# A change to a kernel

A Trainium2 kernel in raw Bass. Each change is traced through the code before it is run; then its result is given, and at the end why.

## The inputs

From the reference program:

~~~python
kernel_name = 'mk_perceiver_d2_seqx_r2_9aad09'
~~~

The reference program's inputs, by name, type and shape:

~~~text
x: float32 [16, 64, 512]
ctx_512: float32 [16, 1601, 256]
L0_xattn_Wq: float32 [512, 512]
L0_xattn_bq: float32 [512]
L0_xattn_Wk: float32 [256, 512]
L0_xattn_bk: float32 [512]
L0_xattn_Wv: float32 [256, 512]
L0_xattn_bv: float32 [512]
L0_xattn_Wo: float32 [512, 512]
L0_xattn_bo: float32 [512]
L0_attn_W_logA: float32 [16, 1, 32]
L0_attn_b_logA: float32 [16, 1]
L0_attn_W_XBC: float32 [16, 160, 32]
L0_attn_b_XBC: float32 [16, 160]
L0_attn_W_gate: float32 [16, 32, 32]
L0_attn_b_gate: float32 [16, 32]
L0_attn_W_out: float32 [512, 512]
L0_attn_b_out: float32 [512]
L0_ffn_router_w: float32 [16, 512]
L0_ffn_router_b: float32 [16]
L0_ffn_w1: float32 [2048, 512]
L0_ffn_b1: float32 [2048]
L0_ffn_w2: float32 [512, 2048]
L0_ffn_b2: float32 [512]
L1_xattn_Wq: float32 [512, 512]
L1_xattn_bq: float32 [512]
L1_xattn_Wk: float32 [256, 512]
L1_xattn_bk: float32 [512]
L1_xattn_Wv: float32 [256, 512]
L1_xattn_bv: float32 [512]
L1_attn_Wq: float32 [512, 64]
L1_attn_Wk: float32 [512, 64]
L1_attn_Wv: float32 [512, 512]
L1_ffn_w_gate: float32 [1536, 512]
L1_ffn_w_up: float32 [1536, 512]
L1_ffn_w_down: float32 [512, 1536]
~~~

## The kernel

This version passes the check below. Parts that the changes do not touch are left out, as marked.

~~~python
from contextlib import ExitStack
import numpy as np
import concourse.bass as bass
from concourse import mybir
F32 = mybir.dt.float32
BF16 = mybir.dt.bfloat16
ALU = mybir.AluOpType
ACT = mybir.ActivationFunctionType
AX = mybir.AxisListType.X
P = 128
B, L, D = 16, 64, 512
TOK = B * L
NT = TOK // P
KD = D // P
NK, CD = 1601, 256
KC = CD // P
H, DH = 16, D // 16
# ... lines 18 to 22 left out
QW = 401
QUARTERS = [(0, QW)] + [(QW + (QW - 1) * c, QW - 1) for c in range(3)]
NKP = 4 * QW
# ... lines 26 to 36 left out
QMAX = 32767.0
class Kit:
    def __init__(self, nc, d, out):
        self.nc, self.d, self.out = nc, d, out
        self.used = []
# ... lines 42 to 47 stand in the diff
    def sb(self, ctx, name, shape, dt=F32):
        return ctx.enter_context(self.nc.sbuf_tensor(name, shape, dt))
    def ps(self, ctx, name, shape, dt=F32):
        return ctx.enter_context(self.nc.psum_tensor(name, shape, dt))
    def sem(self, ctx, name):
        self.used.append(self.nc.alloc_semaphore(name=name))
        return self.used[-1]
    def tile_stats(self, dve, x, t, done):
        dve.wait_ge(*done)
# ... lines 57 to 65 left out
class Norm:
    def __init__(self, k, ctx, name, x, ident, banks, xT, loaded=None, xhat=None, split=None):
        self.split = split
        self.x, self.ident, self.banks, self.xT = x, ident, banks, xT
        self.loaded = loaded
        self.stats = k.sb(ctx, name + "_stats", [P, NT, 6]) if loaded else k.stats
        self.meanvar = k.sb(ctx, name + "_meanvar", [P, NT, 2])
        self.rstd = k.sb(ctx, name + "_rstd", [P, NT, 1])
        self.xhat = k.sb(ctx, name + "_xhat", [P, NT, D]) if xhat is None else xhat
        self.s_stats = k.sem(ctx, name + "_stats_done")
        self.small = k.sb(ctx, name + "_small", [P, 4, NT])
        self.s_var = k.sem(ctx, name + "_var_done")
        self.s_root = k.sem(ctx, name + "_root_done")
        self.s_hat = k.sem(ctx, name + "_xhat_done")
        self.s_low = k.sem(ctx, name + "_low_done")
        self.s_turned = k.sem(ctx, name + "_turned")
        self.s_xT = k.sem(ctx, name + "_xT_done")
    def on_vector(self, dve):
        before = NT if self.loaded else 0
# ... lines 85 to 93 left out
        dve.tensor_scalar(ve, self.meanvar[:, :, 1], EPS, None, ALU.add).then_inc(self.s_var, 1)
        dve.wait_ge(self.s_root, 1)
        dve.reciprocal(r, root).then_inc(self.s_var, 1)
        dve.wait_ge(self.s_var, 2)
        dve.tensor_tensor(u, r, r, ALU.mult).then_inc(self.s_var, 1)
        dve.wait_ge(self.s_var, 3)
        dve.tensor_tensor(u, u, ve, ALU.mult).then_inc(self.s_var, 1)
        dve.wait_ge(self.s_var, 4)
        dve.tensor_scalar(u, u, -0.5, 1.5, ALU.mult, ALU.add).then_inc(self.s_var, 1)
        dve.wait_ge(self.s_var, 5)
        dve.tensor_tensor(self.rstd[:, :, 0], r, u, ALU.mult).then_inc(self.s_var, 1)
        dve.wait_ge(self.s_var, 6)
        for t in range(NT):
            dve.tensor_scalar(self.xhat[:, t, :], self.x[:, t, :], self.meanvar[:, t, 0:1],
                              self.rstd[:, t, :], ALU.subtract, ALU.mult).then_inc(self.s_hat, 1)
    def on_tensor(self, pe):
        for t in range(NT):
            self.turn_on_tensor(pe, t)
    def turn_on_tensor(self, pe, t):
        pe.wait_ge(self.s_hat, t + 1)
        if t >= len(self.banks):
            pe.wait_ge(self.s_xT, t - len(self.banks) + 1)
        for j in range(KD):
            last = pe.transpose(self.banks[t % len(self.banks)][:, j * P:(j + 1) * P],
                                self.xhat[:, t, j * P:(j + 1) * P], self.ident[:])
        last.then_inc(self.s_turned, 1)
# ... lines 120 to 138 left out
def constants(k, ident, tri, low):
    nc = k.nc
    with ExitStack() as ctx:
        s_set = k.sem(ctx, "c_set")
# ... lines 143 to 145 left out
        def _(pool):
# ... lines 147 to 150 left out
            pool.affine_select(out=ident[:], in_=ident[:], compare_op=ALU.not_equal, fill=1.0, base=0,
                               pattern=[[-1, P]], channel_multiplier=1).then_inc(s_done, 1)
            pool.affine_select(out=tri[:], in_=tri[:], compare_op=ALU.is_ge, fill=0.0, base=0,
                               pattern=[[1, P]], channel_multiplier=-1).then_inc(s_done, 1)
            pool.wait_ge(s_done, 2)
            pool.affine_select(out=tri[:, L:P], in_=tri[:, L:P], compare_op=ALU.is_ge, fill=0.0, base=-L,
                               pattern=[[0, P - L]], channel_multiplier=1).then_inc(s_done, 1)
            pool.affine_select(out=low[:], in_=low[:], compare_op=ALU.is_ge, fill=FAR, base=0,
                               pattern=[[-1, P]], channel_multiplier=1).then_inc(s_done, 1)
            pool.wait_ge(s_done, 4)
            pool.affine_select(out=low[:, 0:L], in_=low[:, 0:L], compare_op=ALU.is_ge, fill=FAR, base=L - 1,
                               pattern=[[0, L]], channel_multiplier=-1).then_inc(s_done, 1)
            pool.wait_ge(s_done, 5)
def cross0_queries(k, ident, qT, wk, wv, bk):
    nc, d = k.nc, k.d
    with ExitStack() as ctx:
        x = k.sb(ctx, "q0_x", [P, NT, D])
        xT = k.sb(ctx, "q0_xT", [P, KD, TOK])
# ... lines 169 to 173 left out
        picks = k.sb(ctx, "q0_picks", [P, H, P], BF16)
        banks = [k.ps(ctx, f"q0_bank{n}", [P, 512]) for n in range(4)]
# ... lines 176 to 184 left out
        s_hi = k.sem(ctx, "q0_hi_done")
        s_lo = k.sem(ctx, "q0_lo_done")
        norm = Norm(k, ctx, "q0", x, ident, banks[0:2], xT,
                    lambda t: (s_x, 16) if t < NT // 2 else (s_x2, 16))
        block = ctx.enter_context(nc.Block())
        xv = d["x"].rearrange("(t p) n -> p t n", p=P)
        groups = [(m, c) for m in range(KD) for c in range(TOK // 512)]
# ... lines 192 to 205 left out
        def _(pool):
            pool.memset(picks[:], 0.0).then_inc(s_pick, 1)
            for n in range(3):
                pool.wait_ge(s_pick, n + 1)
                pool.affine_select(out=picks[:], in_=picks[:], compare_op=ALU.not_equal, fill=1.0, base=-32 * n,
                                   pattern=[[-1, H], [0, P]], channel_multiplier=1).then_inc(s_pick, 1)
        @block.vector
        def _(dve):
# ... lines 214 to 220 left out
            for n, (m, c) in enumerate(groups):
# ... lines 222 to 225 left out
                src = qf[:, n % 2, :].rearrange("p (b q) -> p b q", q=L)
# ... lines 227 to 245 left out
PROJ = []
# ... lines 247 to 254 left out
RING = 3
# ... lines 256 to 275 left out
def ring_events(b, p):
    g = RING_BASE[b] + sum(1 for s in PLANS[b][:p] for e in s if e[0] != "pv")
    groups = 0
# ... lines 279 to 287 left out
def cross0_batches(k, ident, qT, wk, wv, bk, catT, bvT, wo):
    nc, d = k.nc, k.d
    with ExitStack() as ctx:
        stage = k.sb(ctx, "x0_stage", [P, 2, KC, QW])
# ... lines 292 to 296 left out
        prob = k.sb(ctx, "x0_prob", [P, 2, NKP])
        pT = k.sb(ctx, "x0_pT", [P, 2, 2, NPT, P], BF16)
        spare = k.x[:].rearrange("p t n -> p (t n)")
# ... lines 300 to 304 left out
        zero = k.sb(ctx, "x0_zero", [P, KC])
# ... lines 306 to 432 left out
        def _(pe):
# ... lines 434 to 436 left out
            def project(n, b_next, g):
                kind, c, m = PROJ[n]
# ... lines 439 to 441 left out
                bank = ring[g % RING]
# ... lines 443 to 509 left out
        def _(act):
            def project_hi(n, par, g):
                kind, c, m = PROJ[n]
# ... lines 513 to 565 left out
        def _(dve):
# ... lines 567 to 570 left out
            def project_hi(n, par, g):
                kind, c, m = PROJ[n]
# ... lines 573 to 580 left out
            def project_lo(n, par, g):
                kind, c, m = PROJ[n]
# ... lines 583 to 608 left out
            for b, plan in enumerate(PLANS):
                for p in range(len(plan)):
# ... lines 611 to 615 left out
                    for e, g, vector in ring_events(b, p):
# ... lines 617 to 620 left out
                        elif e[0] == "out":
                            dve.wait_ge(ring_full, g + 1)
                            tok = slice(L * e[1], L * e[1] + L)
                            for n in range(4):
                                dve.tensor_scalar(catT[:, n // 2, n % 2, tok], ring[g % RING][:, L * n:L * n + L],
                                                  bvT[:, n:n + 1], None, ALU.add).then_inc((hi_done, s_cat, s_cat, ring_free)[n], 1)
                    if b < B:
                        inverse(pair)
def load_x_again(k, sp, x, s_in):
    sp.dma_start(x[:], k.d["x"].rearrange("(t p) n -> p t n", p=P)).then_inc(s_in, 16)
def cross0_output(k, x, catT, wo):
    nc, d = k.nc, k.d
    NB_O = 8
    with ExitStack() as ctx:
        bo = k.sb(ctx, "o0_bo", [P, D])
        banks = [k.ps(ctx, f"o0_bank{n}", [P, 512]) for n in range(8)]
        s_in = k.sem(ctx, "o0_in")
# ... lines 638 to 642 left out
        def _(sp):
            load_x_again(k, sp, x, s_in)
            sp.dma_start(bo[:], d["L0_xattn_bo"].partition_broadcast(P)).then_inc(s_in, 16)
            sp.wait_ge(s_in, 32)
# ... lines 647 to 656 left out
        def _(dve):
            dve.wait_ge(s_in, 32)
            for t in range(NT):
                dve.tensor_tensor(x[:, t, :], x[:, t, :], bo[:], ALU.add).then_inc(s_x, 1)
            for t in range(NT):
                dve.wait_ge(s_x, t + 1)
                dve.wait_ge(s_sum, t + 1)
                dve.tensor_tensor(x[:, t, :], x[:, t, :], banks[t % NB_O][:], ALU.add).then_inc(s_out, 1)
# ... lines 665 to 668 left out
def state_space(k, ident, tri, x):
    nc, d = k.nc, k.d
    with ExitStack() as ctx:
        xT = k.sb(ctx, "m_xT", [P, KD, TOK])
# ... lines 673 to 682 left out
        bO = k.sb(ctx, "m_bO", [P, D])
        part_rows = slice(0, 64 + H)
# ... lines 685 to 687 left out
        xn = k.sb(ctx, "m_xn", [P, NT, D])
        xb = k.sb(ctx, "m_xb", [P, 2, D])
# ... lines 690 to 696 left out
        rest = k.sb(ctx, "m_cum_rest", [P, TOK])
        middle = k.sb(ctx, "m_cum_middle", [P, TOK], BF16)
        decay = k.sb(ctx, "m_decay", [P, 2, 2, 4, P])
        dec = decay[:, 1]
# ... lines 701 to 706 stand in the diff
        s_b = k.sem(ctx, "m_b_in")
        s_p = k.sem(ctx, "m_p_full")
        s_pf = k.sem(ctx, "m_p_free")
        s_x = k.sem(ctx, "m_x_full")
# ... lines 711 to 713 left out
        s_gT = k.sem(ctx, "m_gT_done")
# ... lines 715 to 719 left out
        s_r = k.sem(ctx, "m_r_full")
# ... lines 721 to 725 left out
        s_xo = k.sem(ctx, "m_xo")
        s_out = k.sem(ctx, "m_out")
        norm = Norm(k, ctx, "m", x, ident, banks[0:2], xT)
# ... lines 729 to 732 left out
        GATE_FROM = len(steps) - 2 * KD
        def projected(t):
            return two[1 + t % 2][:].rearrange("p (b n) -> p b n", b=2)[:, :, 0:2 * XA].rearrange(
                "p b (g n) -> p b g n", g=2)
# ... lines 737 to 742 stand in the diff
            sp.dma_start(bX[:], d["L0_attn_bX"].partition_broadcast(P)).then_inc(s_w, 16)
            sp.dma_start(bA[:], d["L0_attn_bA"].partition_broadcast(P)).then_inc(s_w, 16)
            sp.dma_start(wB[:], d["L0_attn_WB"]).then_inc(s_w, 16)
            sp.dma_start(wC[:], d["L0_attn_WC"]).then_inc(s_w, 16)
# ... lines 747 to 749 left out
            sp.dma_start(bG[:], d["L0_attn_bG"]).then_inc(s_b, 16)
            sp.dma_start(bO[:], d["L0_attn_bO"].partition_broadcast(P)).then_inc(s_b, 16)
            sp.dma_start(sel3[:].rearrange("p h n -> p (h n)"), k.picks).then_inc(s_sel3, 16)
            sp.dma_start(wO[:], d["L0_attn_W_out"].rearrange("(g p) n -> p g n", p=P)).then_inc(s_b, 16)
# ... lines 754 to 759 stand in the diff
                pe.wait_ge(norm.s_xT, t + 1)
                if t >= 2:
                    pe.wait_ge(s_xb, t - 1)
                    pe.wait_ge(s_la, t - 1)
                for g in range(KD):
                    last = pe.matmul(banks[2 + 2 * (t % 2) + g // 2][:, XA * (g % 2):XA * (g % 2) + XA],
                                     xT[:, g, t * P:(t + 1) * P], wXA[:, g, :], start=True, stop=True)
                last.then_inc(s_x, 1)
            norm.turn_on_tensor(pe, 0)
            norm.turn_on_tensor(pe, 1)
            pe.wait_ge(s_w, 16 * 6)
            for t in range(NT):
                inputs(t)
                if t + 2 < NT:
                    norm.turn_on_tensor(pe, t + 2)
            def gate(n):
                if n >= 2:
                    pe.wait_ge(s_gT, n - 1)
                pe.matmul(banks[4 + n % 2], wG[:, n // 2, :], xT[:, n // 2, 512 * (n % 2):512 * (n % 2) + 512],
# ... lines 779 to 802 left out
            pe.wait_ge(s_gT, 2 * KD)
# ... lines 804 to 818 left out
            for n, (t, g) in enumerate(units):
# ... lines 820 to 828 left out
                last.then_inc(s_r, 1)
# ... lines 830 to 849 left out
        def _(act):
# ... lines 851 to 866 left out
            for n in range(len(units)):
                act.wait_ge(s_r, 2 * n + 1)
# ... lines 869 to 873 left out
        def _(dve):
            norm.on_vector(dve)
            dve.wait_ge(s_w, 16 * 6)
            for t in range(NT):
# ... lines 878 to 880 left out
                dve.tensor_tensor(xb[:, t % 2, :].rearrange("p (b g n) -> p b g n", b=2, g=2), projected(t)[:, :, :, 0:P],
                                  bX[:].rearrange("p (b g n) -> p b g n", b=2, g=2), ALU.add).then_inc(s_xb, 1)
                dve.tensor_tensor(la[:, t, :].rearrange("p (b g n) -> p b g n", b=2, g=2), projected(t)[:, :, :, P:XA],
                                  bA[:].rearrange("p (b g n) -> p b g n", b=2, g=2), ALU.add).then_inc(s_la, 1)
            dve.wait_ge(s_la, NT)
            dve.wait_ge(s_zero, 1)
# ... lines 887 to 889 left out
            dve.tensor_scalar(barred[:], tri[:].unsqueeze(1).broadcast_to([P, 4, P]), -BARRED, BARRED,
                              ALU.mult, ALU.add).then_inc(s_bar, 1)
            dve.wait_ge(s_c, 1)
            for n in range(2):
# ... lines 894 to 897 left out
                dve.tensor_tensor(rest[part_rows, c], sums, cum3[part_rows, c], ALU.subtract).then_inc(s_cumT, 1)
# ... lines 899 to 902 left out
                dve.tensor_tensor(cum3[low_, c], rest[low_, c], middle[low_, c], ALU.subtract).then_inc(s_cumT, 1)
                dve.wait_ge(s_cumT, 6 * n + 5)
                dve.tensor_scalar(minus3[part_rows, c], cum3[part_rows, c], -1.0, None, ALU.mult).then_inc(s_cumT, 1)
            dve.wait_ge(s_b, 16 * 5)
            for n in range(2 * KD):
                dve.wait_ge(s_g, n + 1)
                dve.tensor_scalar(gT[:, n // 2, 512 * (n % 2):512 * (n % 2) + 512], banks[4 + n % 2],
                                  bG[:, n // 2:n // 2 + 1], None, ALU.add).then_inc(s_gT, 1)
            for t in range(NT):
                dve.tensor_tensor(x[:, t, :], x[:, t, :], bO[:], ALU.add).then_inc(s_xo, 1)
            def gated(n):
                t, g = units[n]
                dve.wait_ge(s_y, n + 1)
                dve.tensor_tensor(yg[:, g, t * P:(t + 1) * P], banks[6 + n % 2][:, 0:P],
                                  gT[:, g, t * P:(t + 1) * P], ALU.mult).then_inc(s_yg, 1)
            def mixed(n):
                dve.wait_ge(s_dec, n + 1)
                dve.wait_ge(s_r, 2 * (n + 1))
                if n >= 2:
                    dve.wait_ge(s_y, n - 1)
                for r in range(2):
                    last = dve.tensor_tensor(mix[:, n % 2, r::2, :], dec[:, n % 2, r::2, :],
                                             banks[2 + 2 * (n % 2) + r][:, 0:2 * P].rearrange("p (a i) -> p a i", a=2),
                                             ALU.mult)
                last.then_inc(s_mix, 1)
            for n, (t, g) in enumerate(units):
# ... lines 929 to 931 left out
            for n in range(len(units) - 3, len(units)):
                gated(n)
            for t in range(NT):
                dve.wait_ge(s_xo, NT)
# ... lines 936 to 978 stand in the diff
        b1 = k.sb(ctx, "f_b1", [P, NB])
        b2 = k.sb(ctx, "f_b2", [P, D])
# ... lines 981 to 1008 stand in the diff
        s_masked = k.sem(ctx, "f_masked_done")
        s_hhi = k.sem(ctx, "f_h_hi_done")
        s_hlo = k.sem(ctx, "f_h_lo_done")
        s_y = k.sem(ctx, "f_y_full")
        s_xo = k.sem(ctx, "f_x_bias")
# ... lines 1014 to 1039 stand in the diff
                                   h[:, 0, blk, 512 * c:512 * c + 512], ALU.subtract).then_inc(s_hlo, 1)
                for i in dq.fronts(n):
                    dq.multiply_on_gpsimd(pool, i)
            for i in range(dq.EARLY, dq.count):
# ... lines 1044 to 1064 stand in the diff
            def masks(n):
                blk, c = groups[n]
                if n >= 2:
# ... lines 1068 to 1093 stand in the diff
                    pe.wait_ge(s_out, t - 1)
                for i, (hh, hw) in enumerate(TERMS):
                    for j in range(NB):
                        last = pe.matmul(banks[t % 2][:], h[:, hh, j, t * P:(t + 1) * P], w2[:, hw, j, :],
                                         start=(i == 0 and j == 0), stop=(i == 2 and j == NB - 1))
                    if i == 2:
                        last.then_inc(s_y, 1)
                    for p in dq.turns(len(groups) + 3 * t + i):
                        dq.turn_on_tensor(pe, p)
        @block.scalar
        def _(act):
            def high(n):
                blk, c = groups[n]
# ... lines 1107 to 1117 stand in the diff
                    act.wait_ge(s_masked, n - 1)
                nc.scalar.activation(act_out[:, n % 2, :], banks[3 + n % 3][:], ACT.Relu,
                                     bias=b1[:, blk:blk + 1]).then_inc(s_relu, 1)
                if n >= 1:
                    high(n - 1)
                for i in dq.turns(n - 1):
                    dq.high_on_scalar(act, i)
            high(len(groups) - 1)
            for i in range(dq.count):
                if dq.turn_at(i) >= len(groups) - 1:
                    dq.high_on_scalar(act, i)
        @block.vector
# ... lines 1130 to 1180 stand in the diff
                    dq.front_on_vector(dve, i)
            dve.wait_ge(s_xo, NT)
            for t in range(NT):
                for slot in range(len(groups) + 3 * t, len(groups) + 3 * t + 3):
                    for i in dq.turns(slot - 1):
                        dq.low_on_vector(dve, i)
                    for i in dq.fronts(slot):
                        dq.front_on_vector(dve, i)
                dve.wait_ge(s_y, t + 1)
                dve.tensor_tensor(x[:, t, :], x[:, t, :], banks[t % 2][:], ALU.add).then_inc(s_out, 1)
                k.tile_stats(dve, x, t, (s_out, t + 1))
            for i in dq.turns(len(groups) + 3 * NT - 1):
                dq.low_on_vector(dve, i)
# ... lines 1194 to 1204 left out
def cross1_queries(k, ident, x, qk, cq, cT, cT_in, cn, cn_in):
    nc, d = k.nc, k.d
    with ExitStack() as ctx:
        xT = k.sb(ctx, "yq_xT", [P, KD, TOK])
# ... lines 1209 to 1214 left out
        banks = [k.ps(ctx, f"yq_bank{n}", [P, 512]) for n in range(8)]
        wide = [banks[n] for n in (2, 3, 5)]
        s_in = k.sem(ctx, "yq_in")
# ... lines 1218 to 1223 left out
        norm = Norm(k, ctx, "yq", x, ident, banks[0:2], xT)
        block = ctx.enter_context(nc.Block())
        groups = [(m, c) for c in range(2) for m in range(KD)]
        kgroups = [(m, c) for c in range(2) for m in range(KC)]
        @block.sync
        def _(sp):
            sp.dma_start(wq[:], d["L1_xattn_Wq"].rearrange("(j p) n -> p j n", p=P)).then_inc(s_in, 16)
            sp.dma_start(wkT[:], d["L1_xattn_WkT"].rearrange("(j p) n -> p j n", p=P)).then_inc(s_in, 16)
            sp.dma_start(bq[:], d["L1_xattn_bq"]).then_inc(s_in, 16)
            sp.dma_start(bk[:], d["L1_xattn_bk"]).then_inc(s_in, 16)
            sp.dma_start(bv[:], d["L1_xattn_bv"].partition_broadcast(P)).then_inc(s_in, 16)
# ... lines 1235 to 1241 left out
            sp.wait_ge(s_in, 80)
        @block.tensor
        def _(pe):
            norm.on_tensor(pe)
            pe.wait_ge(s_in, 80)
# ... lines 1247 to 1287 left out
def cross1_batches(k, ident, x, qk, cq, cT, cT_in, cn, cn_in):
    nc, d = k.nc, k.d
    with ExitStack() as ctx:
        qs = k.sb(ctx, "y_qs", [P, 2, KC, P])
        cqs = k.sb(ctx, "y_cqs", [P, 2])
        prob = k.sb(ctx, "y_prob", [P, 2, NK])
# ... lines 1294 to 1297 left out
        stat = k.sb(ctx, "y_stat", [P, 2, 4])
# ... lines 1299 to 1308 left out
        s_e = k.sem(ctx, "y_exp_done")
# ... lines 1310 to 1320 left out
        def _(sp):
            def load(u, par, ready):
# ... lines 1323 to 1327 left out
                for s in () if one else range(2):
                    src = ctxT[:, bass.ds(2 * u + s, 1)].rearrange("p a j n -> p (a j) n")
# ... lines 1330 to 1334 left out
                for s in () if one else range(2):
                    src = ctxN[:, bass.ds(2 * u + s, 1)].rearrange("p a n -> p (a n)")
# ... lines 1337 to 1465 left out
def self1(k, ident, low, x, wug, wd, w_in):
    nc, d = k.nc, k.d
    with ExitStack() as ctx:
        xT = k.sb(ctx, "s_xT", [P, KD, TOK])
# ... lines 1470 to 1472 left out
        v = k.sb(ctx, "s_v", [P, NT, D])
        sc = k.sb(ctx, "s_sc", [P, NT, P])
        prob = k.sb(ctx, "s_prob", [P, NT, P])
        pT = k.sb(ctx, "s_pT", [P, NT, P])
        stat = k.sb(ctx, "s_stat", [P, 4, NT])
        banks = [k.ps(ctx, f"s_bank{n}", [P, 512]) for n in range(8)]
        s_in = k.sem(ctx, "s_in")
        s_q = k.sem(ctx, "s_q_full")
        s_qc = k.sem(ctx, "s_q_done")
        s_v = k.sem(ctx, "s_v_full")
# ... lines 1483 to 1487 left out
        s_e = k.sem(ctx, "s_exp_done")
        s_t = k.sem(ctx, "s_turned")
        s_tc = k.sem(ctx, "s_turned_done")
        s_r = k.sem(ctx, "s_inv_done")
        s_o = k.sem(ctx, "s_o_full")
        s_x = k.sem(ctx, "s_x_done")
        norm = Norm(k, ctx, "sn", x, ident, banks[0:2], xT)
# ... lines 1495 to 1505 left out
        def _(pe):
# ... lines 1507 to 1514 left out
            def values(t):
# ... lines 1516 to 1520 left out
                last.then_inc(s_v, 1)
# ... lines 1522 to 1533 left out
            for t in range(NT):
                pe.wait_ge(s_e, t + 1)
# ... lines 1536 to 1544 left out
        def _(act):
            norm.on_scalar(nc, act)
            for t in range(NT):
                act.wait_ge(s_v, t + 1)
                nc.scalar.copy(v[:, t, :], banks[t % 2][:]).then_inc(s_vc, 1)
            act.wait_ge(s_b, 1)
            for t in range(NT):
                nc.scalar.activation(prob[:, t, :], sc[:, t, :], ACT.Exp, bias=stat[:, 1, t:t + 1],
                                     scale=float(DQ) ** -0.5, accum_out=stat[:, 2, t:t + 1]).then_inc(s_e, 1)
        @block.vector
        def _(dve):
# ... lines 1556 to 1560 left out
            for t in range(NT):
                dve.tensor_tensor(sc[:, t, :], banks[6 + t // 4][:, P * (t % 4):P * (t % 4) + P], low[:],
                                  ALU.add).then_inc(s_sc, 1)
            dve.wait_ge(s_sc, NT)
            dve.tensor_reduce(stat[:, 0, :], sc[:], AX, ALU.max).then_inc(s_m, 1)
            dve.wait_ge(s_m, 1)
            dve.tensor_scalar(stat[:, 1, :], stat[:, 0, :], -float(DQ) ** -0.5, None, ALU.mult).then_inc(s_b, 1)
# ... lines 1568 to 1571 left out
            dve.wait_ge(s_e, NT)
            dve.reciprocal(stat[:, 3, :], stat[:, 2, :]).then_inc(s_r, 1)
            dve.wait_ge(s_r, 1)
            for t in range(NT):
                dve.wait_ge(s_o, t + 1)
                dve.scalar_tensor_tensor(x[:, t, :], banks[2 + t % 4][:], stat[:, 3, t:t + 1], x[:, t, :],
                                         ALU.mult, ALU.add).then_inc(s_x, 1)
                k.tile_stats(dve, x, t, (s_x, t + 1))
NF = 1536
MF = NF // P
QB = 32
WCOLS = NF * D // P
# ... lines 1584 to 1593 stand in the diff
        self.s_in = [k.sem(ctx, f"w_in{n}") for n in range(self.SLOTS)]
        self.s_unit = k.sem(ctx, "w_units")
        self.s_back = k.sem(ctx, "w_scaled")
        self.s_turn = k.sem(ctx, "w_turned")
        self.s_hi = k.sem(ctx, "w_high")
        self.s_lo = k.sem(ctx, "w_low")
        self.s_out = [k.sem(ctx, f"w_out{n}") for n in range(self.PARTS)]
        self.pieces = []
        for n, name in enumerate(self.MATRICES):
            src = k.d[name].rearrange("(o p) c -> p o c", p=P)
            for a in range(MF):
                j, og = (a // (MF // 4), a % (MF // 4)) if n < 2 else (a, 0)
                c0 = (j * NF if n < 2 else 512 * j) + 512 * og
                self.pieces.append((src[:, 4 * og:4 * og + 4, P * j:P * j + P], k.scratch[name][:, :, c0:c0 + 512]))
        self.count = len(self.pieces)
    def front_at(self, i):
        return self.FIRST + 2 * i if i < self.EARLY else 32 + i - self.EARLY
    def turn_at(self, i):
        return min(self.front_at(i) + 4, 33) if i < self.EARLY else self.front_at(i) + 1
# ... lines 1613 to 1615 left out
        return [i for i in range(self.count) if self.turn_at(i) == slot]
    def on_sync(self, sp):
        def load(i):
            if i >= self.SLOTS:
# ... lines 1620 to 1626 stand in the diff
            if i + self.SLOTS < self.count:
                load(i + self.SLOTS)
            sp.wait_ge(self.s_lo, i + 1)
            sp.dma_start(self.pieces[i][1], self.parts[:, i % self.PARTS]).then_inc(self.s_out[i % self.PARTS], 16)
        for n in range(self.PARTS):
            sp.wait_ge(self.s_out[n], 16 * (self.count // self.PARTS))
    def front_on_vector(self, dve, i):
# ... lines 1634 to 1636 left out
        dve.wait_ge(self.s_in[i % self.SLOTS], 16 * (i // self.SLOTS + 1))
        if i >= self.SLOTS:
            dve.wait_ge(self.s_back, i - self.SLOTS + 1)
        dve.tensor_reduce(s, blocks, AX, ALU.max, apply_absolute_value=True).then_inc(self.s_unit, 1)
        dve.wait_ge(self.s_unit, 6 * i + 1)
        dve.tensor_scalar(s, s, 1.0 / 7.0, 1e-12, ALU.mult, ALU.max).then_inc(self.s_unit, 1)
        dve.wait_ge(self.s_unit, 6 * i + 2)
        dve.reciprocal(inv, s).then_inc(self.s_unit, 1)
        dve.wait_ge(self.s_unit, 6 * i + 3)
        dve.tensor_tensor(blocks, blocks, inv.unsqueeze(2).broadcast_to([P, 512 // QB, QB]),
                          ALU.mult).then_inc(self.s_unit, 1)
        dve.wait_ge(self.s_unit, 6 * i + 4)
        dve.tensor_scalar(w, w, ROUND, None, ALU.add).then_inc(self.s_unit, 1)
        dve.wait_ge(self.s_unit, 6 * i + 5)
        dve.tensor_scalar(w, w, ROUND, 7.0, ALU.subtract, ALU.min).then_inc(self.s_unit, 1)
    def multiply_on_gpsimd(self, pool, i):
        blocks = self.w[:, i % self.SLOTS, :].rearrange("p (b n) -> p b n", n=QB)
        pool.wait_ge(self.s_unit, 6 * i + 6)
        pool.tensor_tensor(blocks, blocks, self.scale[:, i % self.SLOTS, 0].unsqueeze(2).broadcast_to([P, 512 // QB, QB]),
                           ALU.mult).then_inc(self.s_back, 1)
    def turn_on_tensor(self, pe, i):
        pe.wait_ge(self.s_back, i + 1)
        if i:
            pe.wait_ge(self.s_lo, i)
        for a in range(4):
            last = pe.transpose(self.bank[:, P * a:P * a + P], self.w[:, i % self.SLOTS, P * a:P * a + P], self.ident[:])
        last.then_inc(self.s_turn, 1)
    def high_on_scalar(self, act, i):
        act.wait_ge(self.s_turn, i + 1)
        if i >= self.PARTS:
            act.wait_ge(self.s_out[i % self.PARTS], 16 * (i // self.PARTS))
        self.nc.scalar.copy(self.parts[:, i % self.PARTS, 0, :], self.bank[:]).then_inc(self.s_hi, 1)
    def low_on_vector(self, dve, i):
        dve.wait_ge(self.s_hi, i + 1)
        dve.tensor_tensor(self.parts[:, i % self.PARTS, 1, :], self.bank[:], self.parts[:, i % self.PARTS, 0, :],
                          ALU.subtract).then_inc(self.s_lo, 1)
def quant_ffn(k, ident, x, wug, wd, s_w):
    nc, d = k.nc, k.d
    with ExitStack() as ctx:
# ... lines 1676 to 1689 left out
        banks = [k.ps(ctx, f"g_bank{n}", [P, 512]) for n in range(8)]
# ... lines 1691 to 1720 left out
        norm = Norm(k, ctx, "g", x, ident, banks, None, xhat=xhat)
        block = ctx.enter_context(nc.Block())
        groups = [(1, m + a, c) for m in range(0, MF, 2) for c in range(2) for a in range(2)]
# ... lines 1724 to 1784 left out
        def _(act):
# ... lines 1786 to 1793 left out
            def hidden(n):
                w, m, c = groups[n]
                act.wait_ge(s_ug, n + 1)
                nc.scalar.mul((up, gate)[w][:, m, 512 * c:512 * c + 512], banks[2 + n % NB_G][:],
                              unit[:, 0, 0:1]).then_inc(s_ugc, 1)
# ... lines 1799 to 1961 left out
        ident = k.sb(ctx, "ident", [P, P])
# ... lines 1963 to 2006 left out
    ctx = i["ctx_512"]
# ... lines 2008 to 2050 left out
~~~

## The check

Each version is built for the chip and then run in the instruction-level simulator with its race detector on. The run must end, and the outputs must be finite and agree with the reference within bounds. A version can fail by a data race, a semaphore race, a deadlock, NaN or inf, wrong values, a read of memory that it has not written, or a refusal by the build. The simulator fills memory that was never written with NaN and refuses most reads of bytes that still belong to an earlier tile. The race detector takes semaphore waits and drains, with what follows from them, as order. Queue order serves between TensorE's matmuls and transposes, except in the row-tile case below; on another engine it does not order a compute instruction's write after an earlier compute instruction's read, whatever the distance. It also counts as data races, when nothing orders them, two engines on one PSUM bank and 32-partition quadrant, reads included; two matmuls from different row tiles of one tiling mode into one bank and quadrant; and two Pool instructions in which different Q7 cores both read or both write the same 16 partitions, the cores being counted from each operand's start partition. A wait on an engine's compute instruction covers its earlier compute instructions. Most reads of SBUF or PSUM bytes last written under another tensor's name are refused, padding included.

## Change 1, to the kernel above

~~~diff
--- before.py
+++ after.py
@@ -42,6 +42,8 @@
         self.stats = None
         self.x = None
         self.picks = nc.dram_tensor("head_picks", (P, H * P), BF16, kind="Internal").ap()
+        self.w1 = nc.dram_tensor("ffn_w1_parts", (4, P, 2, KD, 512), BF16, kind="Internal").ap()
+        self.w2 = nc.dram_tensor("ffn_w2_parts", (P, 2, NB, D), BF16, kind="Internal").ap()
         self.queries = nc.dram_tensor("q_rows", (B, P // 4, 4 * 2 * KD * L), BF16, kind="Internal").ap()
         self.scratch = {n: nc.dram_tensor(f"parts_{n}", (P, 2, WCOLS), BF16, kind="Internal").ap()
                         for n in Dequant.MATRICES}
@@ -701,6 +703,14 @@
         mix = k.sb(ctx, "m_mix", [P, 2, 4, P])
         two = [k.ps(ctx, f"m_banks{n}", [P, 1024]) for n in range(4)]
         banks = [two[n // 2][:, 512 * (n % 2):512 * (n % 2) + 512] for n in range(8)]
+        spare = xT[:].rearrange("p j n -> p (j n)")
+        fw = spare[:, 0:2048].rearrange("p (u n) -> p u n", u=2)
+        fw_parts = spare[:, 2048:4096].bitcast(BF16).rearrange("p (u h n) -> p u h n", u=2, h=2)
+        zero = k.sb(ctx, "m_zero_col", [P, 1])
+        s_fw = [k.sem(ctx, f"m_fw_in{n}") for n in range(2)]
+        s_fhi = k.sem(ctx, "m_fw_high")
+        s_flo = k.sem(ctx, "m_fw_low")
+        s_fout = [k.sem(ctx, f"m_fw_out{n}") for n in range(2)]
         s_zero = k.sem(ctx, "m_zero")
         s_sel3 = k.sem(ctx, "m_sel3_in")
         s_w = k.sem(ctx, "m_w_in")
@@ -737,6 +747,17 @@
         @block.gpsimd
         def _(pool):
             pool.memset(la3[:], 0.0).then_inc(s_zero, 1)
+            pool.memset(zero[:], 0.0).then_inc(s_zero, 1)
+            pool.wait_ge(s_zero, 2)
+            pool.wait_ge(s_xo, NT)
+            for i in range(16):
+                u = i % 2
+                pool.wait_ge(s_fw[u], 16 * (i // 2 + 1))
+                if i >= 2:
+                    pool.wait_ge(s_fout[u], 32 * (i // 2))
+                pool.tensor_tensor(fw_parts[:, u, 0], fw[:, u], zero[:].broadcast_to([P, 1024]), ALU.add).then_inc(s_fhi, 1)
+                pool.wait_ge(s_fhi, i + 1)
+                pool.tensor_tensor(fw_parts[:, u, 1], fw[:, u], fw_parts[:, u, 0], ALU.subtract).then_inc(s_flo, 1)
         @block.sync
         def _(sp):
             sp.dma_start(wXA[:], d["L0_attn_WXA"]).then_inc(s_w, 16)
@@ -754,6 +775,31 @@
             sp.wait_ge(s_w, 16 * 6)
             sp.wait_ge(s_b, 16 * 5)
             sp.wait_ge(s_sel3, 16)
+            def load_part(i):
+                if i >= 2:
+                    sp.wait_ge(s_flo, i - 1)
+                if i < 8:
+                    src = d["L0_ffn_w1"].rearrange("(j p) n -> p j n", p=P)[:, i // 2, 1024 * (i % 2):1024 * (i % 2) + 1024]
+                    sp.dma_start(fw[:, i % 2], src).then_inc(s_fw[i % 2], 16)
+                else:
+                    src = d["L0_ffn_w2"].rearrange("(j p) n -> p j n", p=P)[:, 2 * (i - 8):2 * (i - 8) + 2, :]
+                    sp.dma_start(fw[:, i % 2].rearrange("p (j n) -> p j n", j=2), src).then_inc(s_fw[i % 2], 16)
+            sp.wait_ge(s_gT, 2 * KD)
+            load_part(0)
+            load_part(1)
+            for i in range(16):
+                for h, done in ((0, s_fhi), (1, s_flo)):
+                    sp.wait_ge(done, i + 1)
+                    src = fw_parts[:, i % 2, h].rearrange("p (q n) -> p q n", q=2)
+                    if i < 8:
+                        to = k.w1[2 * (i % 2):2 * (i % 2) + 2, :, h, i // 2, :].rearrange("q p n -> p q n")
+                    else:
+                        to = k.w2[:, h, 2 * (i - 8):2 * (i - 8) + 2, :]
+                    sp.dma_start(to, src).then_inc(s_fout[i % 2], 16)
+                if i + 2 < 16:
+                    load_part(i + 2)
+            for u in range(2):
+                sp.wait_ge(s_fout[u], 32 * 8)
         @block.tensor
         def _(pe):
             def inputs(t):
@@ -936,43 +982,18 @@
                 dve.wait_ge(s_o, t + 1)
                 dve.tensor_tensor(x[:, t, :], x[:, t, :], banks[6 + t % 2][:], ALU.add).then_inc(s_out, 1)
                 k.tile_stats(dve, x, t, (s_out, t + 1))
-class Split:
-    WIDTH = 2048
-    def __init__(self, k, ctx, name, pieces):
-        self.nc, self.pieces = k.nc, pieces
-        self.stage = k.sb(ctx, name + "_stage", [P, 2, self.WIDTH])
-        self.s_in = [k.sem(ctx, f"{name}_in{n}") for n in range(2)]
-        self.s_hi = k.sem(ctx, name + "_hi_done")
-        self.s_lo = k.sem(ctx, name + "_lo_done")
-    def view(self, n):
-        a, b = self.pieces[n][0].shape[1:]
-        return self.stage[:, n % 2, 0:a * b].rearrange("p (a b) -> p a b", a=a)
-    def on_sync(self, sp):
-        for n, (src, _, _) in enumerate(self.pieces):
-            if n >= 2:
-                sp.wait_ge(self.s_lo, n - 1)
-            sp.dma_start(self.view(n), src).then_inc(self.s_in[n % 2], 16)
-    def high_on_scalar(self, act, which):
-        for n in which:
-            act.wait_ge(self.s_in[n % 2], 16 * (n // 2 + 1))
-            self.nc.scalar.copy(self.pieces[n][1], self.view(n)).then_inc(self.s_hi, 1)
-    def low_on_gpsimd(self, pool):
-        for n, (_, hi, lo) in enumerate(self.pieces):
-            pool.wait_ge(self.s_hi, n + 1)
-            pool.tensor_tensor(lo, self.view(n), hi, ALU.subtract).then_inc(self.s_lo, 1)
 TERMS = ((0, 0), (1, 0), (0, 1))
 NB, BW = 16, 128
 TOPK = NB // 4
 def block_ffn(k, ident, x):
     nc, d = k.nc, k.d
-    F = NB * BW
     with ExitStack() as ctx:
         h = k.sb(ctx, "f_h", [P, 2, NB, TOK], BF16)
         early = h[:, 0].rearrange("p a n -> p (a n)").bitcast(F32)
         xhat = early[:, 0:NT * D].rearrange("p (t n) -> p t n", t=NT)
         xT = early[:, NT * D:2 * NT * D].rearrange("p (j n) -> p j n", j=KD)
         xs = k.sb(ctx, "f_x_split", [P, 2, KD, TOK], BF16)
-        w1 = k.sb(ctx, "f_w1", [P, 2, KD, F], BF16)
+        w1 = k.sb(ctx, "f_w1", [P, 4, 2, KD, 512], BF16)
         w2 = k.sb(ctx, "f_w2", [P, 2, NB, D], BF16)
         rw = k.sb(ctx, "f_router", [P, KD, NB])
         rb = k.sb(ctx, "f_router_b", [P, NB])
@@ -981,28 +1002,29 @@
         logit = k.sb(ctx, "f_logit", [P, NT, NB])
         stat = k.sb(ctx, "f_stat", [P, 3, NT])
         prob = k.sb(ctx, "f_prob", [P, NT, NB])
-        beats = k.sb(ctx, "f_beats", [P, 2, NB, NB])
+        beats = h[:, 1, NB - 4:NB].rearrange("p a n -> p (a n)").bitcast(F32).rearrange(
+            "p (u t i j) -> p u t i j", u=2, t=4, i=NB)
+        order = k.sb(ctx, "f_order", [P, 1, NB])
         lower = k.sb(ctx, "f_lower", [P, NB, NB])
-        rank = k.sb(ctx, "f_rank", [P, NT, NB])
+        rank = k.sb(ctx, "f_rank", [P, 3, NT, NB])
         mask = k.sb(ctx, "f_mask", [P, NT, NB])
         maskT = k.sb(ctx, "f_maskT", [NB, TOK], BF16)
         sel = k.sb(ctx, "f_sel", [NB, NB, P], BF16)
         act_out = k.sb(ctx, "f_relu", [P, 2, 512])
         masked = k.sb(ctx, "f_masked", [P, 2, 512])
         banks = [k.ps(ctx, f"f_bank{n}", [P, 512]) for n in range(8)]
-        pieces = [(d["L0_ffn_w1"].rearrange("(j p) n -> p j n", p=P)[:, j:j + 1, :], w1[:, 0, j:j + 1, :],
-                   w1[:, 1, j:j + 1, :]) for j in range(KD)]
-        pieces += [(d["L0_ffn_w2"].rearrange("(j p) n -> p j n", p=P)[:, j:j + 4, :], w2[:, 0, j:j + 4, :],
-                    w2[:, 1, j:j + 4, :]) for j in range(0, NB, 4)]
-        split = Split(k, ctx, "f_split", pieces)
-        dq = Dequant(k, ctx, split.stage, (split.s_lo, len(pieces)), banks[2], ident)
+        dq = Dequant(k, ctx, k.sb(ctx, "f_stage", [P, 2, 2048]), banks[2], ident)
+        w1_in = [k.sem(ctx, f"f_w1_in{n}") for n in range(4)]
+        w2_in = k.sem(ctx, "f_w2_in")
         s_in = k.sem(ctx, "f_in")
         s_set = k.sem(ctx, "f_set")
-        s_sel = k.sem(ctx, "f_sel_done")
+        s_low = k.sem(ctx, "f_lower_set")
         s_r = k.sem(ctx, "f_router_full")
-        s_v = k.sem(ctx, "f_route_step")
+        s_v = [k.sem(ctx, f"f_route_step{c}") for c in range(2)]
         s_e = k.sem(ctx, "f_exp_done")
-        s_mt = k.sem(ctx, "f_maskT_full")
+        s_order = k.sem(ctx, "f_order_set")
+        s_mtt = k.sem(ctx, "f_maskT_full")
+        s_mt = k.sem(ctx, "f_mask_rows_full")
         s_mtc = k.sem(ctx, "f_maskT_done")
         s_h = k.sem(ctx, "f_h_full")
         s_relu = k.sem(ctx, "f_relu_done")
@@ -1014,26 +1036,27 @@
         s_out = k.sem(ctx, "f_out")
         norm = Norm(k, ctx, "f", x, ident, banks[0:2], xT, xhat=xhat, split=(xs[:, 0], xs[:, 1]))
         block = ctx.enter_context(nc.Block())
-        groups = [(blk, c) for blk in range(NB) for c in range(2)]
+        groups = [(blk, c) for c in range(2) for blk in range(NB)]
+        SECOND = 10
         @block.sync
         def _(sp):
             sp.dma_start(rw[:], d["L0_ffn_router_w"].rearrange("(j p) n -> p j n", p=P)).then_inc(s_in, 16)
             sp.dma_start(rb[:], d["L0_ffn_router_b"].partition_broadcast(P)).then_inc(s_in, 16)
             sp.dma_start(b1[:], d["L0_ffn_b1"]).then_inc(s_in, 16)
             sp.dma_start(b2[:], d["L0_ffn_b2"].partition_broadcast(P)).then_inc(s_in, 16)
-            split.on_sync(sp)
+            sp.dma_start(sel[:].rearrange("p h n -> p (h n)"), k.picks[0:NB]).then_inc(s_in, 16)
+            for q in range(4):
+                sp.dma_start(w1[:, q].rearrange("p h j n -> p (h j n)"),
+                             k.w1[q].rearrange("p h j n -> p (h j n)")).then_inc(w1_in[q], 16)
+            sp.dma_start(w2[:].rearrange("p h j n -> p (h j n)"), k.w2.rearrange("p h j n -> p (h j n)")).then_inc(w2_in, 16)
             dq.on_sync(sp)
-            sp.wait_ge(s_in, 64)
+            sp.wait_ge(s_in, 80)
         @block.gpsimd
         def _(pool):
-            pool.memset(sel[:], 0.0).then_inc(s_set, 1)
             pool.memset(lower[:], 1.0).then_inc(s_set, 1)
-            pool.wait_ge(s_set, 2)
-            pool.affine_select(out=sel[:], in_=sel[:], compare_op=ALU.not_equal, fill=1.0, base=0,
-                               pattern=[[-1, NB], [0, P]], channel_multiplier=1).then_inc(s_sel, 1)
+            pool.wait_ge(s_set, 1)
             pool.affine_select(out=lower[:], in_=lower[:], compare_op=ALU.is_ge, fill=0.0, base=-1,
-                               pattern=[[1, NB], [-1, NB]], channel_multiplier=0).then_inc(s_sel, 1)
-            split.low_on_gpsimd(pool)
+                               pattern=[[1, NB], [-1, NB]], channel_multiplier=0).then_inc(s_low, 1)
             for n, (blk, c) in enumerate(groups):
                 pool.wait_ge(s_hhi, n + 1)
                 pool.tensor_tensor(h[:, 1, blk, 512 * c:512 * c + 512], masked[:, n % 2, :],
@@ -1044,21 +1067,31 @@
                 dq.multiply_on_gpsimd(pool, i)
         @block.tensor
         def _(pe):
-            norm.on_tensor(pe)
-            pe.wait_ge(s_in, 64)
-            for t in range(NT):
+            def routed(t):
                 pe.wait_ge(norm.s_xT, t + 1)
                 for j in range(KD):
-                    last = pe.matmul(banks[2][:, NB * t:NB * t + NB], xT[:, j, t * P:(t + 1) * P], rw[:, j, :],
+                    last = pe.matmul(banks[2 + 4 * (t // 4)][:, NB * (t % 4):NB * (t % 4) + NB], xT[:, j, t * P:(t + 1) * P], rw[:, j, :],
                                      start=(j == 0), stop=(j == KD - 1))
-            last.then_inc(s_r, 1)
+                if t % 4 == 3:
+                    last.then_inc(s_r, 1)
+            norm.turn_on_tensor(pe, 0)
+            norm.turn_on_tensor(pe, 1)
+            pe.wait_ge(s_in, 80)
+            for t in range(NT):
+                if t + 2 < NT:
+                    norm.turn_on_tensor(pe, t + 2)
+                routed(t)
             def hidden(n):
                 blk, c = groups[n]
+                if c == 0 and blk % 4 == 0:
+                    pe.wait_ge(w1_in[blk // 4], 16)
+                if blk == 0:
+                    pe.wait_ge(norm.s_low, 4 * c + 4)
                 if n >= 3:
                     pe.wait_ge(s_relu, n - 2)
                 for i, (hw, hx) in enumerate(TERMS):
                     for j in range(KD):
-                        last = pe.matmul(banks[3 + n % 3][:], w1[:, hw, j, blk * BW:(blk + 1) * BW],
+                        last = pe.matmul(banks[3 + n % 3][:], w1[:, blk // 4, hw, j, blk % 4 * BW:blk % 4 * BW + BW],
                                          xs[:, hx, j, 512 * c:512 * c + 512],
                                          start=(i == 0 and j == 0), stop=(i == 2 and j == KD - 1))
                 last.then_inc(s_h, 1)
@@ -1068,26 +1101,29 @@
                     pe.wait_ge(s_masked, n - 1)
                 pe.matmul(banks[6 + n % 2][:], sel[:, blk, :], maskT[:, 512 * c:512 * c + 512],
                           start=True, stop=True).then_inc(s_mt, 1)
-            pe.wait_ge(split.s_lo, KD)
-            pe.wait_ge(norm.s_low, NT)
-            for n in range(3):
-                hidden(n)
-            pe.wait_ge(s_v, 6 + 6 * NT)
-            for t in range(NT):
-                last = pe.transpose(banks[t // 4][0:NB, P * (t % 4):P * (t % 4) + P], mask[:, t, :], ident[:])
-            last.then_inc(s_mt, 1)
-            pe.wait_ge(s_sel, 2)
-            pe.wait_ge(s_mtc, 2)
-            for n in range(3):
-                if n < 2:
-                    masks(n)
+            def turned_masks(c):
+                pe.wait_ge(s_v[c], 12)
+                for t in range(4):
+                    last = pe.transpose(banks[c][0:NB, P * t:P * t + P], mask[:, 4 * c + t, :], ident[:])
+                last.then_inc(s_mtt, 1)
+            hidden(0)
+            hidden(1)
+            turned_masks(0)
+            hidden(2)
+            pe.wait_ge(s_mtc, 1)
+            masks(0)
+            masks(1)
             for n in range(3, len(groups)):
+                if n == SECOND:
+                    turned_masks(1)
+                if n == NB + 1:
+                    pe.wait_ge(s_mtc, 2)
                 masks(n - 1)
                 hidden(n)
                 for i in dq.turns(n):
                     dq.turn_on_tensor(pe, i)
             masks(len(groups) - 1)
-            pe.wait_ge(split.s_lo, KD + 4)
+            pe.wait_ge(w2_in, 16)
             pe.wait_ge(s_hlo, len(groups))
             for t in range(NT):
                 if t >= 2:
@@ -1107,11 +1143,10 @@
                 act.wait_ge(s_masked, n + 1)
                 nc.scalar.copy(h[:, 0, blk, 512 * c:512 * c + 512], masked[:, n % 2, :]).then_inc(s_hhi, 1)
             norm.on_scalar(nc, act)
-            split.high_on_scalar(act, range(0, 2))
-            act.wait_ge(s_v, 3)
-            nc.scalar.activation(prob[:], logit[:], ACT.Exp).then_inc(s_e, 1)
-            split.high_on_scalar(act, range(2, KD + 4))
-            act.wait_ge(s_in, 64)
+            for c in range(2):
+                act.wait_ge(s_v[c], 3)
+                nc.scalar.activation(prob[:, 4 * c:4 * c + 4, :], logit[:, 4 * c:4 * c + 4, :], ACT.Exp).then_inc(s_e, 1)
+            act.wait_ge(s_in, 80)
             for n, (blk, c) in enumerate(groups):
                 act.wait_ge(s_h, n + 1)
                 if n >= 2:
@@ -1130,51 +1165,84 @@
         def _(dve):
             norm.on_vector(dve)
             norm.low_on_vector(dve)
-            dve.wait_ge(s_in, 64)
-            dve.wait_ge(s_r, 1)
-            dve.tensor_tensor(logit[:], banks[2][:, 0:NT * NB].rearrange("p (t n) -> p t n", t=NT),
-                              rb[:].unsqueeze(1).broadcast_to([P, NT, NB]), ALU.add).then_inc(s_v, 1)
-            dve.wait_ge(s_v, 1)
-            dve.tensor_reduce(stat[:, 0, :], logit[:], AX, ALU.max).then_inc(s_v, 1)
-            dve.wait_ge(s_v, 2)
-            dve.tensor_tensor(logit[:], logit[:], stat[:, 0, :].unsqueeze(2).broadcast_to([P, NT, NB]),
-                              ALU.subtract).then_inc(s_v, 1)
-            dve.wait_ge(s_e, 1)
-            dve.tensor_reduce(stat[:, 1, :], prob[:], AX, ALU.add).then_inc(s_v, 1)
-            dve.wait_ge(s_v, 4)
-            dve.reciprocal(stat[:, 2, :], stat[:, 1, :]).then_inc(s_v, 1)
-            dve.wait_ge(s_v, 5)
-            dve.tensor_tensor(prob[:], prob[:], stat[:, 2, :].unsqueeze(2).broadcast_to([P, NT, NB]),
-                              ALU.mult).then_inc(s_v, 1)
-            dve.wait_ge(s_v, 6)
-            dve.wait_ge(s_sel, 2)
-            for t in range(NT):
-                pj = prob[:, t, :].unsqueeze(1).broadcast_to([P, NB, NB])
-                pi = prob[:, t, :].unsqueeze(2).broadcast_to([P, NB, NB])
-                if t:
-                    dve.wait_ge(s_v, 6 + 6 * t)
-                dve.tensor_tensor(beats[:, 0], pj, pi, ALU.is_gt).then_inc(s_v, 1)
-                dve.tensor_tensor(beats[:, 1], pj, pi, ALU.is_equal).then_inc(s_v, 1)
-                dve.wait_ge(s_v, 6 + 6 * t + 2)
-                dve.tensor_tensor(beats[:, 1], beats[:, 1], lower[:], ALU.mult).then_inc(s_v, 1)
-                dve.wait_ge(s_v, 6 + 6 * t + 3)
-                dve.tensor_tensor(beats[:, 0], beats[:, 0], beats[:, 1], ALU.add).then_inc(s_v, 1)
-                dve.wait_ge(s_v, 6 + 6 * t + 4)
-                dve.tensor_reduce(rank[:, t, :], beats[:, 0], AX, ALU.add).then_inc(s_v, 1)
-                dve.wait_ge(s_v, 6 + 6 * t + 5)
-                dve.tensor_scalar(mask[:, t, :], rank[:, t, :], float(TOPK), None, ALU.is_lt).then_inc(s_v, 1)
-            dve.wait_ge(s_mt, 1)
-            for n in range(2):
-                dve.tensor_copy(maskT[:, 512 * n:512 * n + 512], banks[n][0:NB, :]).then_inc(s_mtc, 1)
-            for t in range(NT):
-                dve.tensor_tensor(x[:, t, :], x[:, t, :], b2[:], ALU.add).then_inc(s_xo, 1)
+            dve.wait_ge(s_in, 80)
+            dve.wait_ge(s_low, 1)
+            dve.tensor_reduce(order[:, 0, :], lower[:], AX, ALU.add).then_inc(s_order, 1)
+            def tiles(c):
+                return slice(4 * c, 4 * c + 4)
+            def wide(a):
+                return a.unsqueeze(2).broadcast_to([P, 4, NB])
+            def softmax(c):
+                dve.wait_ge(s_r, c + 1)
+                z, p, s = logit[:, tiles(c), :], prob[:, tiles(c), :], stat[:, :, tiles(c)]
+                dve.tensor_tensor(z, banks[2 + 4 * c][:, 0:4 * NB].rearrange("p (t n) -> p t n", t=4),
+                                  rb[:].unsqueeze(1).broadcast_to([P, 4, NB]), ALU.add).then_inc(s_v[c], 1)
+                dve.wait_ge(s_v[c], 1)
+                dve.tensor_reduce(s[:, 0], z, AX, ALU.max).then_inc(s_v[c], 1)
+                dve.wait_ge(s_v[c], 2)
+                dve.tensor_tensor(z, z, wide(s[:, 0]), ALU.subtract).then_inc(s_v[c], 1)
+                dve.wait_ge(s_e, c + 1)
+                dve.tensor_reduce(s[:, 1], p, AX, ALU.add).then_inc(s_v[c], 1)
+                dve.wait_ge(s_v[c], 4)
+                dve.reciprocal(s[:, 2], s[:, 1]).then_inc(s_v[c], 1)
+                dve.wait_ge(s_v[c], 5)
+                dve.tensor_tensor(p, p, wide(s[:, 2]), ALU.mult).then_inc(s_v[c], 1)
+            def compared(c):
+                p = prob[:, tiles(c), :]
+                dve.wait_ge(s_v[c], 6)
+                dve.tensor_tensor(beats[:, 0], p.unsqueeze(2).broadcast_to([P, 4, NB, NB]),
+                                  p.unsqueeze(3).broadcast_to([P, 4, NB, NB]), ALU.is_ge).then_inc(s_v[c], 1)
+            def below(c):
+                dve.wait_ge(s_v[c], 7)
+                dve.tensor_tensor(beats[:, 1], beats[:, 0], lower[:].unsqueeze(1).broadcast_to([P, 4, NB, NB]),
+                                  ALU.mult).then_inc(s_v[c], 1)
+            def beaten(c):
+                dve.wait_ge(s_v[c], 8)
+                dve.tensor_reduce(rank[:, 0, tiles(c), :], beats[:, 1], AX, ALU.add).then_inc(s_v[c], 1)
+            def beating(c):
+                dve.wait_ge(s_v[c], 8)
+                dve.tensor_reduce(rank[:, 1, tiles(c), :], beats[:, 1].rearrange("p t i j -> p t j i"), AX,
+                                  ALU.add).then_inc(s_v[c], 1)
+            def masked_of(c):
+                dve.wait_ge(s_v[c], 10)
+                dve.tensor_tensor(rank[:, 2, tiles(c), :], rank[:, 0, tiles(c), :], rank[:, 1, tiles(c), :],
+                                  ALU.subtract).then_inc(s_v[c], 1)
+                dve.wait_ge(s_v[c], 11)
+                dve.wait_ge(s_order, 1)
+                dve.scalar_tensor_tensor(mask[:, tiles(c), :], rank[:, 2, tiles(c), :], float(NB - 1 - TOPK),
+                                         order[:].broadcast_to([P, 4, NB]), ALU.add, ALU.is_lt).then_inc(s_v[c], 1)
+            def turned_mask(c):
+                dve.wait_ge(s_mtt, c + 1)
+                dve.tensor_copy(maskT[:, 512 * c:512 * c + 512], banks[c][0:NB, :]).then_inc(s_mtc, 1)
+            softmax(0)
+            compared(0)
+            below(0)
+            beaten(0)
+            beating(0)
+            masked_of(0)
+            softmax(1)
+            turned_mask(0)
             for n, (blk, c) in enumerate(groups):
                 dve.wait_ge(s_relu, n + 1)
-                dve.wait_ge(s_mt, n + 2)
+                dve.wait_ge(s_mt, n + 1)
                 if n >= 2:
                     dve.wait_ge(s_hlo, n - 1)
                 dve.tensor_tensor(masked[:, n % 2, :], act_out[:, n % 2, :], banks[6 + n % 2][:],
                                   ALU.mult).then_inc(s_masked, 1)
+                if n == 0:
+                    compared(1)
+                elif n == 1:
+                    below(1)
+                elif n == 2:
+                    beaten(1)
+                elif n == 3:
+                    beating(1)
+                elif n == 4:
+                    masked_of(1)
+                elif n == SECOND:
+                    turned_mask(1)
+                elif n >= NB and n - NB < NT:
+                    dve.tensor_tensor(x[:, n - NB, :], x[:, n - NB, :], b2[:], ALU.add).then_inc(s_xo, 1)
                 for i in dq.turns(n - 1):
                     dq.low_on_vector(dve, i)
                 for i in dq.fronts(n):
@@ -1584,10 +1652,10 @@
 class Dequant:
     MATRICES = ("L1_ffn_w_up", "L1_ffn_w_gate", "L1_ffn_w_down")
     SLOTS, PARTS = 4, 3
-    EARLY = 14
-    FIRST = 4
-    def __init__(self, k, ctx, stage, free, bank, ident):
-        self.k, self.nc, self.bank, self.ident, self.free = k, k.nc, bank, ident, free
+    EARLY = 13
+    FIRST = 6
+    def __init__(self, k, ctx, stage, bank, ident):
+        self.k, self.nc, self.bank, self.ident = k, k.nc, bank, ident
         self.w = stage[:].rearrange("p a n -> p (a n)").rearrange("p (s n) -> p s n", n=512)
         self.scale = k.sb(ctx, "w_scale", [P, self.SLOTS, 2, 512 // QB])
         self.parts = k.sb(ctx, "w_parts", [P, self.PARTS, 2, 512], BF16)
@@ -1620,7 +1688,6 @@
                 sp.wait_ge(self.s_turn, i - self.SLOTS + 1)
             sp.dma_start(self.w[:, i % self.SLOTS, :].rearrange("p (o c) -> p o c", o=4),
                          self.pieces[i][0]).then_inc(self.s_in[i % self.SLOTS], 16)
-        sp.wait_ge(*self.free)
         for i in range(self.SLOTS):
             load(i)
         for i in range(self.count):
~~~

### Trace

1. The diff, hunk by hunk.
- Kit: DRAM tensors `w1` (4,P,2,KD,512) and `w2` (P,2,NB,D), bf16.
- `state_space` names: `fw` and `fw_parts` are views of `xT`. New are `m_zero_col`, `s_fw`, `s_fhi`, `s_flo` and `s_fout`.
- Pool: a second `s_zero` increment, then 16 split trips.
- Sync: 16 loads and 32 stores.
- `Split` is removed.
- `block_ffn` tensors: `w1` by quarters, `beats` over `h[:, 1, 12:16]`, `order`, `rank` widened, own stage.
- Semaphores: `s_v` per half, `s_mtt`, `s_low`, `w1_in`, `w2_in`; `s_in` reaches 80.
- PE: router in banks 2 and 6, masks turned per half, groups ordered by `c`. ACT: exp per half. DVE: new ranking.
- `Dequant`: EARLY 13, FIRST 6, no `free`.

2. Views in `state_space`. `xT` holds 4*1024 = 4096 fp32. `fw` takes 0:2048 as two slots of 1024. The other 2048 fp32 become 4096 bf16 = 2*2*1024. The views are disjoint and carry one tensor name.

3. Is `xT` still read when load 0 lands? Sync waits `s_gT` >= 8. Each `s_gT` follows `dve.wait_ge(s_g, n + 1)`, so all eight gate matmuls and the PE work before them are covered. Whether a projection that reads `xT` follows the last gate lies in lines 779 to 802, which are left out; printed lines show no later reader.

4. Split trips. Trip 0: load gives `s_fw[0]`=16, pool adds zero and raises `s_fhi` to 1, waits for it, subtracts, `s_flo`=1. Trip 2: the load waits `s_flo` >= 1; pool waits `s_fw[0]` >= 32 and `s_fout[0]` >= 32. That is exactly both stores of trip 0. Trip 15: `s_fw[1]` >= 128, `s_fout[1]` >= 224, seven earlier pairs. Could load i+2's increments meet trip i's wait? The load follows `s_flo` i+1, so pool is past it. The end waits are 32*8. Two stores share a semaphore, but only the full 32 is waited for, as the Trainium skill's DMA page on semaphore counts requires.

5. `s_zero`: DVE waits 1, and the `la3` memset is the first of two Pool increments, hence still covered. Pool waits 2 before reading `zero`. `wait_ge(s_xo, NT)` needs only DVE, which needs no Pool work beyond that memset in the printed lines. Pool operands all start at partition 0, so each core keeps its own partitions. No PSUM operand reaches Pool.

6. DRAM indices. i=5: j=2, columns 1024:2048, quarters 2 and 3, [P,2,512] on both sides. i=15: rows 14:16 of `w2`. All of `w1` (8 trips times two halves) and `w2` is written before sync's final waits, and `block_ffn` reads the same layouts.

7. `sel` from `k.picks[0:NB]`. The picks are 1 where p - h - 32n = 0. For p < 16 and h < 16 only n=0 matches, giving p == h, the old `sel`. Five DMAs make 80, and every wait on `s_in` was raised to 80.

8. PE opening. Turns 0 and 1, then turn t+2 and `routed(t)`. Turn t+2 waits `s_xT` >= t+1, already possible. Tiles 0-3 go to bank 2, 4-7 to bank 6, each with its own `s_r` increment. DVE reads bank 2 while PE may write bank 6: separate banks.

9. Bank 6 is reused by `masks(0)`. PE waits `s_mtc` >= 1; DVE issues `turned_mask(0)` after `softmax(1)`, whose bank read is covered. Banks 0 and 1: `turned_masks(c)` waits `s_v[c]` >= 12, behind `norm.low_on_vector`, and PE has seen `s_xT` = 8. Bank 2 is first touched by dq at slot 10, after DVE fronts.

10. Do the opening waits cycle? `softmax(0)` needs `s_r` 1 and exp 0. DVE reaches `s_v[0]`=12 with no PE mask. `softmax(1)` needs `s_r` 2, issued before `hidden(0)`. ACT does both exps before any relu, and PE's three hidden groups fill banks 3, 4, 5 without a relu wait. No cycle.

11. `s_v` counts: softmax 1-6, compared 7, below 8, beaten 9, beating 10, difference 11, mask 12. PE's 12 agrees. Same-engine overwrites: `compared(1)` rewrites `beats[:, 0]`, last read by increment 8 of half 0, which `beaten(0)` awaited. `below(1)` rewrites `beats[:, 1]`, whose readers 9 and 10 `masked_of(0)` awaited. In-place `z` and `p` follow waits 2 and 5.

12. `beats` shape: 4*1024 bf16 = 2048 fp32 = 2*4*16*16. Operands have three free dimensions, such as [P,4,16,16] with a zero step; the kept `xb` add also has three. The transposed reduce reads [P,4,16,16] into [P,4,16].

13. Ranking. `lower[i,j]` = 1 for j < i, so `order[i]` = i. `rank0[i]` counts j < i with p_j >= p_i. `rank1[i]` counts k > i with p_i >= p_k. The true rank is rank0 + (15 - i) - rank1. Rank < 4 equals rank0 - rank1 + 11 < i, and `NB - 1 - TOPK` = 11. Ties go to the lower index, as before.

14. `h` overlays. Does pool overwrite `beats` early? Blocks 12-15 are first written at n=12, after `s_hhi` 13, `s_masked` 13, and hence DVE's n=3 `beating(1)`. The high half over `xhat` and `xT` starts after `s_masked` 1, which follows `softmax(1)` and `s_r` 2: all router reads and turns are done, and the lows are earlier on DVE.

15. Main loop. `masks` run 0, 1, then n-1 for n=3..31, then 31: 32 in all, against DVE's n+1. At PE n=10, `turned_masks(1)` needs DVE n=4, which needs `masks(4)`, issued at n=5. At n=17, `s_mtc` 2 needs DVE n=10, which needs `masks(10)`, issued at n=11. Group 16 is the first with c=1, so order is right. `hidden(0)` waits `s_low` 4 for token tiles 0-3 and `hidden(16)` waits 8. The body of `low_on_vector` is left out; the printed total of NT fits one per tile.
`b2` adds run at n=16..23, giving `s_xo`=8; the earlier reads of `x` are covered by many later DVE waits.

16. Weights: `w1_in[blk//4]` is awaited at blk 0, 4, 8, 12 in the first half; `blk % 4 * BW` stays within 512. `w2_in` is awaited before output.

17. Dequant: 36 pieces. Piece 12: front 30, turn 33. Piece 13: front 32, turn 33. Piece 35: front 54, turn 55, the last slot (32+24-1). At slot 33 PE's turn 13 waits `s_lo` 13, which DVE gives at slot 34 before any `s_y` wait; DVE slot 33 needs load 14, whose `s_turn` 11 came at slot 30. Load 17 needs `s_turn` 14 and sync past `s_lo` 13, both available before DVE's slot 36. No cycle. ACT takes turns up to 30 in the loop and >= 31 after. Pool takes i >= 13 after. The stage is fresh, so the dropped `free` wait guards nothing; its size replaces the old one, and `beats` frees 2 KiB against about 1.1 KiB added.

18. Weighing. No printed line gives a fault. The riskiest access is the DMA over `xT` in `state_space`, closed by `sp.wait_ge(s_gT, 2 * KD)` as far as the lines are printed; next is bank 6, closed by `pe.wait_ge(s_mtc, 1)`. The forecast is a pass, with the remaining doubt in the unprinted projection steps.

Verdict before the run: it passes the check (chance of passing: 80 in 100).

### Result

The version passed the check. It also gave the right result on a Trainium2 chip.

## Why change 1 passed

A near version failed with a data race:

~~~text
RaceCondition: Single-core race (core 0)
WRITE(f_h) without proper synchronization with prior op WRITE(f_h) which is DVE instruction #1228, but this WRITE is only synchronized with DVE instructions through #1227.
Prior Instruction I-21644 : DVE TensorTensor wait:S[f_route_step1]>=6 out=[dt.float32@f_h_set+8192:[[16384, 128], [1, 1024]]] in=[dt.float32@f_prob_set+64:[[128, 128], [16, 4], [0, 16], [1, 16]], dt.float32@f_prob_set+64:[[128, 128], [1, 64], [0, 16]]] op=AluOpType.is_ge  update:S[f_route_step1]++1
[cut]
~~~

From that version to this one:

~~~diff
--- before.py
+++ after.py
@@ -1003,5 +1003,5 @@
         stat = k.sb(ctx, "f_stat", [P, 3, NT])
         prob = k.sb(ctx, "f_prob", [P, NT, NB])
-        beats = h[:, 1].rearrange("p a n -> p (a n)").bitcast(F32)[:, 0:2 * 4 * NB * NB].rearrange(
+        beats = h[:, 1, NB - 4:NB].rearrange("p a n -> p (a n)").bitcast(F32).rearrange(
             "p (u t i j) -> p u t i j", u=2, t=4, i=NB)
         order = k.sb(ctx, "f_order", [P, 1, NB])
~~~

The easiest place to break is scratch `beats`, which shares bytes with `h`. In the loop, `compared(1)` to `beating(1)` are issued only after the masked products of n=0 to 3. Pool meanwhile writes the low half for `groups[n]` after `pool.wait_ge(s_hhi, n + 1)`, which through ACT's `act.wait_ge(s_masked, n + 1)` covers DVE only up to masked product n.

`h[:, 1, NB - 4:NB]` puts `beats` in blocks 12 to 15. Pool first writes there at n=12, behind `s_masked` 13. That product is on DVE after `beating(1)`, the last access to `beats`, so its wait covers all four steps.

The near version laid `beats` over the start of `h[:, 1]`, blocks 0 to 3. The message's prior write is `compared(1)`: `is_ge`, wait `f_route_step1`>=6, offset 8192 fp32 in `f_h_set`, the start of `h[:, 1]`. The later writer is cut; likely it is Pool's low write of group 0, ordered only through #1227, likely masked product 0, while `compared(1)` is #1228. The deciding rule, from the check and the message, is that a wait on an engine's compute instruction covers its earlier compute instructions, not its later ones.

The trace in hindsight. The forecast was right. Step 14 decided it: blocks 12-15 first written at n=12, after `s_masked` 13 and so after `beating(1)`. Step 18 ranked the DMA over `xT` and bank 6 as riskiest and did not name the `beats` overlay, which is where the near version broke. Step 3 rested on the left-out lines of the projection part, and step 15 on the left-out body of `low_on_vector`. The pass settles both as far as the checker goes: no later read of `xT` raced with load 0, and `s_low` reached its counts. The chip run gave the right result.

To carry over. When scratch is laid over a buffer that another engine fills block by block, find the first block-write inside the overlay and check that its wait chain reaches past the scratch's last access, not merely past the step issued just before it.
